# A change to a kernel

A Trainium2 kernel in Tile for eight cores. Each change is traced through the code before it is run; then its result is given, and at the end why.

## The inputs

From the reference program:

~~~python
kernel_name = 'mk_cond_resid_d4_seqx_r2_b9a6c9'
~~~

The reference program's inputs, by name, type and shape, before any split over the cores:

~~~text
x: bfloat16 [128, 128, 2048]
cond_128: bfloat16 [128, 128]
fside_S_0: bfloat16 [128]
L0_cond_weight: bfloat16 [128, 32, 9]
L0_cond_c_weight: bfloat16 [128, 128]
L1_cond_W0: bfloat16 [128, 128]
L1_cond_b0: bfloat16 [128]
L1_cond_W1: bfloat16 [128, 128]
L1_cond_b1: bfloat16 [128]
L1_cond_W2: bfloat16 [128, 8]
L1_cond_b2: bfloat16 [8]
L1_cond_weight: bfloat16 [8, 128, 128, 1]
L1_cond_bias_k: bfloat16 [8, 128]
L2_cond_W0: bfloat16 [128, 128]
L2_cond_b0: bfloat16 [128]
L2_cond_W1: bfloat16 [128, 128]
L2_cond_b1: bfloat16 [128]
L2_cond_W2: bfloat16 [128, 8]
L2_cond_b2: bfloat16 [8]
L2_cond_weight: bfloat16 [8, 128, 128, 1]
L2_cond_bias_k: bfloat16 [8, 128]
L3_cond_weight: bfloat16 [128, 32, 9]
L3_cond_c_weight: bfloat16 [128, 128]
~~~

## The kernel

This version passes the check below.

~~~python
from contextlib import ExitStack
from concourse import bass, mybir
from concourse.libnrt import ArmIdentity, get_dma_mask_from_physical
from concourse.masks import make_identity
NB = 18
NSLOT = 4
NRING = 9
NARMS = 128
L = 2048
H = L // 4
BF = mybir.dt.bfloat16
F32 = mybir.dt.float32
ACTF = mybir.ActivationFunctionType
ALU = mybir.AluOpType
AX = mybir.AxisListType
ET = mybir.EngineType
def input_shard_spec():
    return {}
def _routes():
    arms = [ArmIdentity(k, n=NARMS) for k in range(NARMS)]
    return {a.logical: a for a in arms}
def kernel(tc, ins, outs):
    nc = tc.nc
    out = outs[0]
    x = ins["x"]
    with ExitStack() as es:
        pool = es.enter_context(tc.tile_pool(name="keep", bufs=1))
        pbig = es.enter_context(tc.tile_pool(name="pbig", bufs=6, space=bass.MemoryType.PSUM))
        psml = es.enter_context(tc.tile_pool(name="psml", bufs=2, space=bass.MemoryType.PSUM))
        def ps_small(shape, dt, name):
            return psml.tile(shape, dt, name=name, tag="psml")
        def pbig_tile(name, shape=(128, H), dt=F32):
            return pbig.tile(list(shape), dt, name=name, tag="pbig")
        def sb(name, shape, dt=BF, tag=None):
            return pool.tile(shape, dt, name=name, tag=tag or name)
        def pair(name, shape, dt=BF):
            return [sb(f"{name}{i}", shape, dt) for i in range(2)]
        rbuf = sb("rbuf", [128, NSLOT, 7, L])
        o_ring = [sb(f"o{i}", [128, L]) for i in range(NRING)]
        xn = pair("xn", [128, L])
        X_t = pair("X", [128, 4, 514])
        P_t = pair("P", [128, 4, 514])
        y_t = pair("y", [128, 4, H])
        acc_t = pair("acc", [128, 128], F32)
        acc_odd = sb("acc_odd", [128, 128], F32)
        m0_t = pair("m0", [128, 128])
        m1_t = pair("m1", [128, 128])
        MT_t = pair("MT", [128, 128])
        bm_t = pair("bm", [128, 4], F32)
        ident = sb("ident", [128, 128])
        cond = sb("cond", [128, 128])
        W0 = pair("W0", [128, 128])
        W1 = pair("W1", [128, 128])
        W2 = sb("W2", [128, 2, 8])
        brow = sb("brow", [1, 5, 128])
        b2row = sb("b2row", [1, 2, 8])
        bk = sb("bk", [16, 2, 128])
        wn = pair("wn", [128, 32, 9])
        wp = pair("wp", [128, 16, 32])
        cw = pair("cw", [128, 128])
        wk = pair("wk", [128, 8, 128])
        w2T = sb("w2T", [128, 8, 128])
        Wt = pair("Wt", [128, 12, 128])
        onesb = sb("onesb", [16, 128])
        warm = sb("warm", [1, 8], F32)
        S = sb("S", [128, 4, 32])
        G = sb("G", [128, 4], F32)
        condT = sb("condT", [128, NB])
        bias = sb("bias", [128, 2, NB], F32)
        ex = sb("ex", [128, 2, 2, 8], F32)
        att = sb("att", [128, 2, NB, 8], F32)
        rs = sb("rs", [128, 2, 2], F32)
        bkT = sb("bkT", [128, 2, 8], F32)
        NR = NB - 2
        bv = sb("bv", [128, 2, 2], F32)
        b1v = sb("b1v", [128, NB])
        b2rep = sb("b2rep", [128, 4, NB], F32)
        dg = o_ring[NRING - 1][:].rearrange("p (i k c) -> p i k c", i=2, k=8)
        zeros = o_ring[0]
        ident_sq = ident[:, 0:128]
        def x_at(r):
            return o_ring[r + 3] if r in (2, 3) else xn[r % 2]
        def load_x(r, p, lo=0, hi=L):
            b = p * 2 + r if r < 2 else p * 16 + (r - 2)
            nc.sync.dma_start(
                out=x_at(r)[:, lo:hi], in_=x[bass.ds(b, 1), :, lo:hi].rearrange("o c l -> (o c) l")
            )
        def slot(r):
            return r if r < NRING else 2 + (r - NRING) % (NRING - 2)
        def load_wk(i):
            nc.sync.dma_start(
                out=wk[i][:],
                in_=ins[f"L{i + 1}_cond_weight"][:, :, :, :].rearrange("k o i u -> o k (i u)"),
            )
        phys = _routes()
        mid, edge, head = H // 2, H // 2 + 16, H // 2 + 32
        es.enter_context(tc.manual_schedule())
        nc.vector.memset(zeros[:, 0:128], 0.0)
        nc.vector.memset(bk[:], 0.0)
        nc.scalar.dma_start(out=cond[:], in_=ins["cond_128"][:, :])
        nc.scalar.activation(warm[:], zeros[0:1, 0:8], ACTF.Gelu)
        nc.sync.dma_start(out=wn[0][:], in_=ins["L0_cond_weight"][:, :, :])
        for i in (0, 1):
            nc.scalar.dma_start(out=W0[i][:], in_=ins[f"L{i + 1}_cond_W0"][:, :])
        for i in (0, 1):
            nc.gpsimd.dma_start(out=brow[:, i, :], in_=ins[f"L{i + 1}_cond_b0"][:].unsqueeze(0))
        make_identity(nc, ident_sq)
        for i in (0, 1):
            nc.gpsimd.dma_start(out=brow[:, 2 + i, :], in_=ins[f"L{i + 1}_cond_b1"][:].unsqueeze(0))
        for i in (0, 1):
            nc.gpsimd.dma_start(out=b2row[:, i, :], in_=ins[f"L{i + 1}_cond_b2"][:].unsqueeze(0))
        nc.gpsimd.dma_start(out=brow[:, 4, :], in_=ins["fside_S_0"][:].unsqueeze(0))
        for i in (0, 1):
            nc.gpsimd.dma_start(out=bk[8 * i : 8 * i + 8, i, :], in_=ins[f"L{i + 1}_cond_bias_k"][:, :])
        pid = nc.partition_id()
        load_x(0, pid, 0, 4 * head)
        for i in (0, 1):
            nc.sync.dma_start(out=W1[i][:], in_=ins[f"L{i + 1}_cond_W1"][:, :])
        for i in (0, 1):
            nc.sync.dma_start(out=W2[:, i, :], in_=ins[f"L{i + 1}_cond_W2"][:, :])
        for i, ln in ((0, "L0"), (1, "L3")):
            nc.sync.dma_start(out=cw[i][:], in_=ins[f"{ln}_cond_c_weight"][:, :])
        load_x(0, pid, 4 * head, L)
        load_wk(0)
        nc.sync.dma_start(out=wn[1][:], in_=ins["L3_cond_weight"][:, :, :])
        load_wk(1)
        load_x(1, pid)
        load_x(2, pid)
        nc.vector.memset(onesb[:], 1.0)
        for w in wp:
            nc.vector.memset(w[:, 0:3, :], 0.0)
            nc.vector.memset(w[:, 12:16, :], 0.0)
        for P in X_t + P_t:
            nc.vector.memset(P[:, :, 0:1], 0.0)
            nc.vector.memset(P[:, :, 513:514], 0.0)
        nc.vector.memset(G[:], 0.0)
        for g in range(4):
            nc.vector.memset(G[32 * g : 32 * g + 32, g : g + 1], 1.0)
        def warm_pe(n):
            pz = pbig_tile("pz", (128, 128))
            for _ in range(n):
                nc.tensor.matmul(pz[:], lhsT=zeros[:, 0:128], rhs=zeros[:, 0:128], start=True, stop=True)
        def evac(eng, o, i, b=None):
            if eng == "A":
                if b is None:
                    nc.scalar.copy(o, i)
                else:
                    nc.scalar.activation(o, i, ACTF.Identity, bias=b)
            elif b is None:
                nc.vector.tensor_copy(o, i)
            else:
                nc.vector.tensor_scalar(o, i, b, None, op0=ALU.add)
        def wp_fill(i, eng):
            eng.tensor_copy(wp[i][:, 3:12, :], wn[i][:].rearrange("p c t -> p t c"))
            eng.tensor_tensor(wp[i][:, 7, :], wp[i][:, 7, :], S[:, 0, :], op=ALU.add)
        def conv_weights(i, engs, groups=(0, 4, 8)):
            for a in groups:
                pw = pbig_tile("pw", (128, 4, 128), BF)
                for b in range(4):
                    nc.tensor.transpose(
                        pw[:, b, :],
                        wp[i][:, a + b : a + b + 4, :].rearrange("p t c -> p (t c)"),
                        ident_sq,
                    )
                evac(engs[a // 4], Wt[i][:, a : a + 4, :], pw[:])
        cwT = sb("cwT", [128, 2, 128], tag="wn0")
        def conv_bias_in():
            pc = ps_small([128, 2, 128], BF, "pc")
            for i in (0, 1):
                nc.tensor.transpose(pc[:, i, :], cw[i][:], ident_sq)
            nc.vector.tensor_copy(cwT[:], pc[:])
        def conv_bias():
            pb = ps_small([128, 2, NB], F32, "pb")
            for i in (0, 1):
                nc.tensor.matmul(pb[:, i, :], lhsT=cwT[:, i, :], rhs=condT[:], start=True, stop=False)
                nc.tensor.matmul(
                    pb[:, i, :], lhsT=brow[:, 4, :], rhs=onesb[0:1, 0:NB], start=False, stop=True
                )
            return pb
        def mlp(W, rhs, rows, h):
            ph = ps_small([128, 2, NB], F32, "ph")
            for i in (0, 1):
                nc.tensor.matmul(ph[:, i, :], lhsT=W[i][:], rhs=rhs(i), start=True, stop=False)
                nc.tensor.matmul(
                    ph[:, i, :], lhsT=brow[:, rows + i, :], rhs=onesb[0:1, 0:NB], start=False, stop=True
                )
            nc.scalar.activation(h[:], ph[:], ACTF.Gelu)
        def softmax_first(lg):
            v = lg[:, 0:32].rearrange("p (i r k) -> p i r k", i=2, r=2)
            mx = sb("mx", [128, 2, 2], F32)
            d = sb("d", [128, 2, 2, 8], F32)
            bb = sb("bb", [128, 2, 8], F32)
            nc.vector.tensor_copy(bb[:], lg[:, 32:48].rearrange("p (i k) -> p i k", i=2))
            nc.vector.tensor_tensor(
                d[:], v, bb[:].unsqueeze(2).broadcast_to([128, 2, 2, 8]), op=ALU.add
            )
            nc.vector.tensor_reduce(mx[:], d[:], axis=AX.X, op=ALU.max)
            nc.vector.tensor_tensor(
                d[:], d[:], mx[:].unsqueeze(3).broadcast_to([128, 2, 2, 8]), op=ALU.subtract
            )
            nc.scalar.activation(ex[:, :, 0:2, :], d[:], ACTF.Exp)
        def normalise_first(between):
            sm = sb("sm", [128, 2, 2], F32, tag="mx")
            nc.vector.tensor_reduce(sm[:], ex[:, :, 0:2, :], axis=AX.X, op=ALU.add)
            between[0]()
            nc.vector.reciprocal(rs[:], sm[:])
            between[1]()
            nc.vector.tensor_tensor(
                att[:, :, 0:2, :],
                ex[:, :, 0:2, :],
                rs[:].unsqueeze(3).broadcast_to([128, 2, 2, 8]),
                op=ALU.mult,
            )
        def mix_bias_first(one, two):
            pr = sb("pr", [128, 2, 2, 8], F32, tag="d")
            nc.vector.tensor_tensor(
                pr[:],
                att[:, :, 0:2, :],
                bkT[:].unsqueeze(2).broadcast_to([128, 2, 2, 8]),
                op=ALU.mult,
            )
            one()
            nc.vector.tensor_reduce(bv[:, :, 0:2], pr[:], axis=AX.X, op=ALU.add)
            two()
            return mix_bias_rows(bv[:], 0, 2)
        def mix_bias_rows(src, r0, n):
            nc.vector.tensor_copy(b1v[:, r0 : r0 + n], src[:, 0, :])
            gb = sb(f"gb{r0}", [128, 4, n])
            nc.vector.tensor_tensor(
                gb[:],
                G[:].unsqueeze(2).broadcast_to([128, 4, n]),
                src[:, 1, :].unsqueeze(1).broadcast_to([128, 4, n]),
                op=ALU.mult,
            )
            return gb
        def mix_bias_mm(gb, r0, n):
            p4 = ps_small([128, 4, n], F32, "p4")
            nc.tensor.matmul(p4[:], lhsT=S[:].rearrange("p a b -> p (a b)"), rhs=gb[:], start=True, stop=True)
            nc.vector.tensor_copy(b2rep[:, :, r0 : r0 + n], p4[:])
        def logits_rest(lg):
            for i in (0, 1):
                o = lg[0:NR, 8 * i : 8 * i + 8]
                nc.tensor.matmul(o, lhsT=h2[:, i, 2:NB], rhs=W2[:, i, :], start=True, stop=False)
                nc.tensor.matmul(o, lhsT=onesb[0:1, 0:NR], rhs=b2row[:, i, :], start=False, stop=True)
        aT = sb("aT", [NR, 2, 8])
        def softmax_rest(lg):
            v = lg[0:NR, 0:16].rearrange("p (i k) -> p i k", i=2)
            mx = sb("mxr", [NR, 2], F32)
            d = sb("dr", [NR, 2, 8], F32)
            nc.vector.tensor_reduce(mx[:], v, axis=AX.X, op=ALU.max)
            nc.vector.tensor_tensor(d[:], v, mx[:].unsqueeze(2).broadcast_to([NR, 2, 8]), op=ALU.subtract)
            nc.scalar.activation(d[:], d[:], ACTF.Exp)
            return d
        def normalise_rest(d, between=()):
            def step(n):
                if n < len(between):
                    between[n]()
            sm = sb("smr", [NR, 2], F32, tag="mxr")
            nc.vector.tensor_reduce(sm[:], d[:], axis=AX.X, op=ALU.add)
            step(0)
            rc = sb("rcr", [NR, 2], F32)
            nc.vector.reciprocal(rc[:], sm[:])
            step(1)
            nc.vector.tensor_tensor(aT[:], d[:], rc[:].unsqueeze(2).broadcast_to([NR, 2, 8]), op=ALU.mult)
            step(2)
            big = sb("big", [NR, 2, NR, 8])
            nc.vector.tensor_tensor(
                big[:],
                aT[:].unsqueeze(2).broadcast_to([NR, 2, NR, 8]),
                ident[0:NR, 0:NR].unsqueeze(1).unsqueeze(3).broadcast_to([NR, 2, NR, 8]),
                op=ALU.mult,
            )
            return big
        def spread_rest(big):
            prep = ps_small([128, 2, NR, 8], F32, "prep")
            nc.tensor.matmul(prep[:], lhsT=onesb[0:NR, :], rhs=big[:], start=True, stop=True)
            nc.vector.tensor_copy(att[:, :, 2:NB, :], prep[:])
        atT = sb("atT", [16, NR])
        def spread_bias():
            pat = pbig_tile("pat", (16, NR), BF)
            nc.tensor.transpose(pat[:], aT[:].rearrange("p i k -> p (i k)"), ident[0:NR, 0:NR])
            nc.vector.tensor_copy(atT[:], pat[:])
        def mix_bias_rest(atT):
            pbv = ps_small([128, 2, NR], F32, "pbv")
            for i in (0, 1):
                nc.tensor.matmul(pbv[:, i, :], lhsT=bk[:, i, :], rhs=atT[:], start=True, stop=True)
            return mix_bias_rows(pbv[:], 2, NR)
        def mats_bias_mm(r, o):
            for g in range(4):
                for j in range(4):
                    nc.tensor.matmul(
                        o[32 * j : 32 * j + 32, g : g + 1],
                        lhsT=m1_t[r % 2][:, 32 * g : 32 * g + 32],
                        rhs=b1v[:, r : r + 1],
                        start=True,
                        stop=True,
                    )
        def mats_mm(r, between=None):
            m0, m1, MT, bm = m0_t[r % 2], m1_t[r % 2], MT_t[r % 2], bm_t[r % 2]
            pm = ps_small([128, 132], F32, "pm")
            nc.tensor.matmul(pm[:, 0:128], lhsT=m0[:, 0:128], rhs=m1[:], start=True, stop=True)
            if between is None:
                mats_bias_mm(r, pm[:, 128:132])
                nc.scalar.copy(MT[:], pm[:, 0:128])
                nc.vector.tensor_tensor(bm[:], pm[:, 128:132], b2rep[:, :, r], op=ALU.add)
            else:
                nc.scalar.copy(MT[:], pm[:, 0:128])
                between()
                pmb = pbig_tile("pmb", (128, 4))
                mats_bias_mm(r, pmb[:])
                nc.vector.tensor_tensor(bm[:], pmb[:], b2rep[:, :, r], op=ALU.add)
        def stt_ops(r):
            ops = []
            for k in range(8):
                for i, w in ((0, wk[0]), (1, w2T)):
                    m = (m0_t, m1_t)[i][r % 2][:, 0:128]
                    acc = acc_t[i]
                    def op(i=i, k=k, w=w, m=m, acc=acc):
                        nc.vector.scalar_tensor_tensor(
                            m if k == 7 else acc[:],
                            w[:, k, :],
                            att[:, i, r, k : k + 1],
                            ident_sq if k == 0 else acc[:],
                            op0=ALU.mult,
                            op1=ALU.add,
                        )
                    ops.append(op)
            return ops
        queue = []
        def pop(n):
            for _ in range(min(n, len(queue))):
                queue.pop(0)()
        def poly_g(r, g, eng, lo=0, hi=H):
            ps = pbig_tile("psx")
            xv = x_at(r)[:].rearrange("p (m j) -> p j m", j=4)
            for j in range(4):
                nc.tensor.matmul(
                    ps[32 * j : 32 * j + 32, 0 : hi - lo],
                    lhsT=ident[:, 32 * g : 32 * g + 32],
                    rhs=xv[:, j, lo:hi],
                    start=True,
                    stop=True,
                )
            evac(eng, X_t[r % 2][:, g, 1 + lo : 1 + hi], ps[:, 0 : hi - lo])
        def conv_jp(i, r, jp, eng, lo=0, hi=H, between=None):
            src = (X_t, P_t)[i][r % 2]
            if i == 0:
                dst = y_t[r % 2][:, jp, lo:hi]
            else:
                dst = o_ring[slot(r)][:].rearrange("p (m j) -> p m j", j=4)[:, lo:hi, jp]
            ps = pbig_tile("psc")
            for s in range(3):
                for g in range(4):
                    nc.tensor.matmul(
                        ps[32 * g : 32 * g + 32, 0 : hi - lo],
                        lhsT=Wt[i][:, 4 * s - jp + 3, 32 * g : 32 * g + 32],
                        rhs=src[:, g, s + lo : s + hi],
                        start=s == 0,
                        stop=s == 2,
                    )
            if between is not None:
                between()
            evac(eng, dst, ps[:, 0 : hi - lo], bias[:, i, r : r + 1])
        def mix_g(r, g, eng, lo=0, hi=H):
            y, MT, bm = y_t[r % 2], MT_t[r % 2], bm_t[r % 2]
            ps = pbig_tile("psm")
            for j in range(4):
                nc.tensor.matmul(
                    ps[32 * j : 32 * j + 32, 0 : hi - lo],
                    lhsT=MT[:, 32 * g : 32 * g + 32],
                    rhs=y[:, j, lo:hi],
                    start=True,
                    stop=True,
                )
            evac(eng, P_t[r % 2][:, g, 1 + lo : 1 + hi], ps[:, 0 : hi - lo], bm[:, g : g + 1])
        def body(r, hi):
            def conv_in(jps):
                if r + 1 < hi:
                    for jp in jps:
                        conv_jp(0, r + 1, jp, "ADAA"[jp])
            for g in range(4):
                mix_g(r, g, "ADAA"[g])
                if g == 1:
                    pop(5)
            conv_in((0, 1))
            pop(3)
            for jp in range(4):
                conv_jp(1, r, jp, "ADAA"[jp])
                if jp == 1:
                    pop(5)
            conv_in((2,))
            pop(16)
            conv_in((3,))
            if r + 1 < hi:
                mats_mm(r + 1)
            if r + 2 < hi:
                for g in range(4):
                    poly_g(r + 2, g, "ADAA"[g])
                if r + 4 < hi:
                    load_x(r + 4, pid)
                queue.extend(stt_ops(r + 2))
        def body_half(r):
            for g in range(4):
                mix_g(r, g, "ADAD"[g])
            pop(3)
            conv_jp(0, r + 1, 0, "A")
            for lo in (0, mid):
                for jp in range(4):
                    conv_jp(1, r, jp, "AADA"[jp], lo, lo + mid)
                    if jp == 1:
                        pop(4)
            pop(16)
            for jp in range(1, 4):
                conv_jp(0, r + 1, jp, "ADAA"[jp])
            mats_mm(r + 1)
            for g in range(4):
                poly_g(r + 2, g, "ADAA"[g])
            load_x(r + 4, pid)
            queue.extend(stt_ops(r + 2))
        warm_pe(13)
        for g in range(4):
            q = slice(32 * g, 32 * g + 32)
            nc.vector.tensor_copy(S[q, :, :], ident[q, q].unsqueeze(1).broadcast_to([32, 4, 32]))
        wp_fill(0, nc.vector)
        pt = ps_small([128, 128], BF, "pt")
        nc.tensor.transpose(pt[:], cond[:], ident_sq)
        nc.vector.tensor_copy(condT[:, 0:2], pt[:, bass.ds(pid * 2, 2)])
        nc.vector.tensor_copy(condT[:, 2:NB], pt[:, bass.ds(pid * 16, 16)])
        warm_pe(5)
        h1 = sb("h1", [128, 2, NB])
        h2 = sb("h2", [128, 2, NB])
        lo0, lo1, lo2, lo3 = (0, head), (0, edge), (0, edge), (0, mid)
        hi0, hi1, hi2, hi3 = (head, H), (edge, H), (edge, H), (mid, H)
        def P(r, w, engs, gs=range(4)):
            for g in gs:
                poly_g(r, g, engs[g], *w)
        def C(r, w, engs, jps=range(4)):
            for jp in jps:
                conv_jp(0, r, jp, engs[jp], *w)
        def M(r, w, engs):
            for g in range(4):
                mix_g(r, g, engs[g], *w)
        def V(r, w, engs, at=None):
            for jp in range(4):
                conv_jp(1, r, jp, engs[jp], *w)
                if at and jp in at:
                    at[jp]()
        conv_weights(0, "D", (0,))
        mlp(W0, lambda i: condT[:], 0, h1)
        conv_weights(0, "-D", (4,))
        P(0, lo0, "AD", (0, 1))
        mlp(W1, lambda i: h1[:, i, :], 2, h2)
        nc.scalar.activation(warm[:], onesb[0:1, 0:8], ACTF.Exp)
        conv_weights(0, "--D", (8,))
        lg = ps_small([128, 48], F32, "lg")
        first = lg[:, 0:32].rearrange("p (i r k) -> p i r k", i=2, r=2)
        for i in (0, 1):
            for r in (0, 1):
                nc.tensor.matmul(
                    first[:, i, r, :],
                    lhsT=h2[:, i, r : r + 1].broadcast_to([128, 128]),
                    rhs=W2[:, i, :],
                    start=True,
                    stop=True,
                )
        nc.tensor.matmul(
            lg[:, 32:48], lhsT=onesb[0:1, :], rhs=b2row[:].rearrange("p i k -> p (i k)"), start=True, stop=True
        )
        softmax_first(lg)
        conv_bias_in()
        P(0, lo0, "--DA", (2, 3))
        P(0, hi0, "AAAA")
        pb = conv_bias()
        halves = [(i, k) for i in (0, 1) for k in range(8)]
        def diag(sel, eng, r=0, dst=dg):
            for i, k in sel:
                e = ex[:, i, r, k : k + 1]
                o = dst[:, i, k, :] if r == 0 else dst[:, k, :]
                if eng == "A":
                    nc.scalar.activation(o, ident_sq, ACTF.Copy, scale=e)
                else:
                    v = nc.vector if eng == "D" else nc.gpsimd
                    v.tensor_scalar(o, ident_sq, e, None, op0=ALU.mult)
        nsem = 7 * NSLOT + NSLOT + 1 + 35
        cc = es.enter_context(
            tc.collective(replica_groups=[list(range(8))], shared_outs=[rbuf[:]], sems=nsem)
        )
        diag(halves[14:16], "P")
        wp_fill(1, nc.gpsimd)
        diag(halves[13:14], "P")
        tmp = o_ring[NRING - 2][:, 0:1024].rearrange("p (k c) -> p k c", k=8)
        nc.gpsimd.tensor_tensor(
            tmp, wk[0][:], ex[:, 0, 1, :].unsqueeze(2).broadcast_to([128, 8, 128]), op=ALU.mult
        )
        nc.gpsimd.tensor_tensor(tmp[:, 0:4], tmp[:, 0:4], tmp[:, 4:8], op=ALU.add)
        nc.gpsimd.tensor_tensor(tmp[:, 0:2], tmp[:, 0:2], tmp[:, 2:4], op=ALU.add)
        nc.gpsimd.tensor_tensor(acc_t[0][:], tmp[:, 0], tmp[:, 1], op=ALU.add)
        diag(halves[0:3], "D")
        nc.vector.tensor_copy(bias[:], pb[:])
        diag(halves[3:9], "D")
        C(0, lo1, "AAAA")
        paa = ps_small([128, 128], F32, "paa")
        for k in range(8):
            nc.tensor.matmul(paa[:], lhsT=dg[:, 0, k, :], rhs=wk[0][:, k, :], start=k == 0, stop=k == 7)
        pk = ps_small([128, 16], F32, "pk")
        for i in (0, 1):
            nc.tensor.matmul(pk[:], lhsT=bk[:, i, :], rhs=ident[0:16, 0:16], start=i == 0, stop=i == 1)
        normalise_first([lambda k=k: diag(halves[k : k + 1], "D") for k in (9, 10)])
        diag(halves[11:13], "D")
        def fold(pa, i, r, m):
            nc.vector.scalar_tensor_tensor(
                m[:, 0:128], pa[:], rs[:, i, r : r + 1], ident_sq, op0=ALU.mult, op1=ALU.add
            )
        fold(paa, 0, 0, m0_t[0])
        nc.vector.tensor_copy(bkT[:], pk[:].rearrange("p (i k) -> p i k", i=2))
        pab = pbig_tile("pab", (128, 128))
        for k in range(8):
            nc.tensor.matmul(pab[:], lhsT=wk[1][:, k, :], rhs=dg[:, 1, k, :], start=k == 0, stop=k == 7)
        gb0 = mix_bias_first(lambda: fold(pab, 1, 0, m1_t[0]), lambda: None)
        conv_weights(1, "AD", (0, 4))
        def fill():
            conv_weights(1, "--A", (8,))
            mix_bias_mm(gb0, 0, 2)
        mats_mm(0, fill)
        q, qe = mid // 2, mid // 2 + 16
        M(0, (0, qe), "ADAD")
        lg2 = ps_small([128, 16], F32, "lg2")
        logits_rest(lg2)
        C(0, hi1, "A", (0,))
        V(0, (0, q), "ADAD")
        M(0, (qe, edge), "ADAD")
        C(0, hi1, "-A", (1,))
        dr = softmax_rest(lg2)
        C(0, hi1, "--D", (2,))
        V(0, (q, mid), "ADAD")
        big = normalise_rest(dr)
        C(0, hi1, "---A", (3,))
        for a in (0, 4):
            pw = pbig_tile("pw2", (128, 4, 128), BF)
            for b in range(4):
                nc.tensor.transpose(pw[:, b, :], wk[1][:, a + b, :], ident_sq)
            evac("DA"[a // 4], w2T[:, a : a + 4, :], pw[:])
        M(0, hi2, "ADAD")
        P(1, lo0, "AAAA")
        nc.vector.scalar_tensor_tensor(
            m0_t[1][:, 0:128], acc_t[0][:], rs[:, 0, 1:2], ident_sq, op0=ALU.mult, op1=ALU.add
        )
        def second_op(k):
            acc = (acc_t[1], acc_odd)[k % 2]
            a1 = att[:, 1, 1, k : k + 1]
            if k == 1:
                nc.vector.tensor_scalar(acc[:], w2T[:, k, :], a1, None, op0=ALU.mult)
            else:
                nc.vector.scalar_tensor_tensor(
                    acc[:], w2T[:, k, :], a1, ident_sq if k == 0 else acc[:], op0=ALU.mult, op1=ALU.add
                )
        for k in range(3):
            second_op(k)
        second_op(3)
        V(0, hi3, "AAAA", {2: lambda: [second_op(k) for k in range(4, 8)]})
        nc.vector.tensor_tensor(m1_t[1][:, 0:128], acc_t[1][:], acc_odd[:], op=ALU.add)
        queue.extend(stt_ops(2))
        def half_round(r, fill):
            C(r, lo1, "AAAA" if r > 1 else "ADAD")
            pop(16 if r > 1 else 0)
            mats_mm(r)
            if r > 1:
                queue.extend(stt_ops(r + 1))
            fill[0]()
            M(r, lo2, "ADAD")
            fill[1]()
            C(r, hi1, "AA", (0, 1))
            pop(1)
            V(r, lo3, "AADA", {1: lambda: pop(1), 3: lambda: pop(3)})
            C(r, hi1, "--AD", (2, 3))
            fill[2]()
            M(r, hi2, "ADAD")
            pop(3)
            fill[3]()
            V(r, hi3, "AADA", {1: lambda: pop(3), 3: lambda: pop(3)})
        ctx = {}
        half_round(
            1,
            [
                lambda: (P(1, hi0, "AA", (0, 1)), spread_rest(big), spread_bias()),
                lambda: (P(1, hi0, "--AA", (2, 3)), pop(2)),
                lambda: (ctx.update(gb=mix_bias_rest(atT)), P(2, (0, H), "A", (0,))),
                lambda: (mix_bias_mm(ctx["gb"], 2, NR), P(2, (0, H), "-ADA", (1, 2, 3))),
            ],
        )
        recv = [cc.sems[7 * k : 7 * k + 7] for k in range(NSLOT)]
        credit = cc.sems[7 * NSLOT : 8 * NSLOT]
        done = cc.sems[8 * NSLOT]
        early = cc.sems[8 * NSLOT + 1 :]
        pre = [early[7 * k : 7 * k + 7] for k in range(5)]
        cols = [slice(0, L // 2), slice(L // 2, L)]
        qcols = [slice(0, L // 4), slice(L // 4, L // 2)]
        def parts(r):
            s = r % NSLOT
            if r == 0:
                return [(qcols[0], pre[0]), (qcols[1], pre[4]), (cols[1], recv[0])]
            if r < 6:
                return [(cols[0], pre[s]), (cols[1], recv[s])]
            return [(slice(0, L), recv[s])]
        def stores(r):
            if r > 0:
                return [(p, c, [sems]) for c, sems in parts(r) for p in range(r > 1, 8)]
            a, b, h = parts(0)
            first = [(p, (a, b)[k]) for p, k in ((0, 0), (1, 0), (2, 0), (0, 1), (3, 0), (1, 1), (2, 1))]
            rest = [(p, cols[0], [a[1], b[1]]) for p in range(4, 8)]
            whole = [(p, h[0], [h[1]]) for p in range(8)]
            return [(p, c, [sems]) for p, (c, sems) in first] + rest + [(3, b[0], [b[1]])] + whole
        def exchange(lo, hi, first, last):
            for arm in tc.SwitchCoreId(engines=[ET.Pool, ET.SP], n=NARMS):
                rank = arm.logical % 8
                base = arm.logical - rank
                root = phys[base]
                if rank != 0:
                    mask = get_dma_mask_from_physical(int(arm), int(root))
                    for r in range(lo, hi):
                        s = r % NSLOT
                        if r >= NSLOT:
                            cc.wait_inc(credit[s], 1, block_collective=True)
                        for c, sems in parts(r):
                            cc.remote_dma(
                                rbuf[:, s, rank - 1, c],
                                o_ring[slot(r)][:, c],
                                remote_sem=sems[rank - 1],
                                pid=root.pa.pnc,
                                routing_id=root.pa.rid,
                                dma_engine_mask=mask,
                            )
                    continue
                peers = [phys[base + p] for p in range(1, 8)]
                incs = [bin(get_dma_mask_from_physical(int(q), int(arm))).count("1") for q in peers]
                sent = 0
                for r in range(first, last):
                    s = r % NSLOT
                    for p, c, sems in stores(r):
                        if p == 0:
                            nc.sync.dma_start(out=out[r, :, c], in_=o_ring[r][:, c])
                            continue
                        b = 2 * p + r if r < 2 else 16 * p + r - 2
                        for sem in sems:
                            cc.wait_inc(sem[p - 1], incs[p - 1], acquire=[rbuf[:, s, p - 1, c]])
                        nc.sync.dma_start(out=out[b, :, c], in_=rbuf[:, s, p - 1, c])
                    if r + NSLOT < NB:
                        for p, q in enumerate(peers):
                            m = get_dma_mask_from_physical(int(arm), int(q))
                            cc.remote_sem_update(
                                credit[s],
                                pid=q.pa.pnc,
                                routing_id=q.pa.rid,
                                dma_engine_mask=m & -m,
                                release=[rbuf[:, s, p, :]],
                                local_sem=done,
                            )
                            sent += 1
                if sent:
                    cc.wait_inc(done, sent, block_collective=True)
        cut = NRING
        with tc.If(pid > 0):
            load_x(3, pid)
            load_x(4, pid)
            load_x(5, pid)
            for r in (2, 3):
                half_round(
                    r,
                    [
                        lambda: P(r + 1, (0, H), "A", (0,)),
                        lambda: pop(2),
                        lambda: P(r + 1, (0, H), "-A", (1,)),
                        lambda: P(r + 1, (0, H), "--DA", (2, 3)),
                    ],
                )
            load_x(6, pid)
            C(4, (0, H), "AA", (0, 1))
            pop(16)
            mats_mm(4)
            C(4, (0, H), "--DA", (2, 3))
            P(5, (0, H), "ADAA")
            load_x(7, pid)
            queue.extend(stt_ops(5))
            for r in range(4, 6):
                body_half(r)
            for r in range(6, cut):
                body(r, NB)
        exchange(0, cut, 0, 0)
        last = cut + NRING - 2
        with tc.If(pid > 0):
            for r in range(cut, last):
                body(r, NB)
        exchange(cut, last, 0, 0)
        with tc.If(pid > 0):
            for r in range(last, NB):
                body(r, NB)
        exchange(last, NB, 0, NB)
~~~

## The check

Each version is built for the chip and then run in the instruction-level simulator with its race detector on. The run must end, and the outputs must be finite and agree with the reference within bounds. A version can fail by a data race, a semaphore race, a deadlock, NaN or inf, wrong values, a read of memory that it has not written, or a refusal by the build. The simulator fills memory that was never written with NaN and refuses most reads of bytes that still belong to an earlier tile. Tile gives a tile its slot at its first write; tiles of one tag take their slots in the order in which the code first writes them, while other ready work may be reordered; a deadlock over slots is found when the kernel is built. The race detector takes semaphore waits and drains, with what follows from them, as order. Queue order serves between TensorE's matmuls and transposes, except in the row-tile case below; on another engine it does not order a compute instruction's write after an earlier compute instruction's read, whatever the distance. It also counts as data races, when nothing orders them, two engines on one PSUM bank and 32-partition quadrant, reads included; two matmuls from different row tiles of one tiling mode into one bank and quadrant; and two Pool instructions in which different Q7 cores both read or both write the same 16 partitions, the cores being counted from each operand's start partition. A wait on an engine's compute instruction covers its earlier compute instructions. Most reads of SBUF or PSUM bytes last written under another tensor's name are refused, padding included.

## Change 1, to the kernel above

~~~diff
--- before.py
+++ after.py
@@ -404,13 +404,14 @@
                 mix_g(r, g, "ADAD"[g])
             pop(3)
             conv_jp(0, r + 1, 0, "A")
+            conv_jp(0, r + 1, 1, "D")
             for lo in (0, mid):
                 for jp in range(4):
                     conv_jp(1, r, jp, "AADA"[jp], lo, lo + mid)
                     if jp == 1:
                         pop(4)
             pop(16)
-            for jp in range(1, 4):
+            for jp in range(2, 4):
                 conv_jp(0, r + 1, jp, "ADAA"[jp])
             mats_mm(r + 1)
             for g in range(4):
@@ -560,30 +561,34 @@
         V(0, hi3, "AAAA", {2: lambda: [second_op(k) for k in range(4, 8)]})
         nc.vector.tensor_tensor(m1_t[1][:, 0:128], acc_t[1][:], acc_odd[:], op=ALU.add)
         queue.extend(stt_ops(2))
-        def half_round(r, fill):
-            C(r, lo1, "AAAA" if r > 1 else "ADAD")
-            pop(16 if r > 1 else 0)
+        def half_round(r, fill, started=False):
+            C(r, lo1, "AAAA" if started else "ADAD", range(1, 4) if started else range(4))
+            pop(16)
+            fill[0]()
             mats_mm(r)
             if r > 1:
                 queue.extend(stt_ops(r + 1))
-            fill[0]()
+            fill[1]()
             M(r, lo2, "ADAD")
-            fill[1]()
-            C(r, hi1, "AA", (0, 1))
+            fill[2]()
+            pop(2)
+            C(r, hi1, "-A", (1,))
             pop(1)
-            V(r, lo3, "AADA", {1: lambda: pop(1), 3: lambda: pop(3)})
+            V(r, lo3, "AADA", {1: lambda: pop(1)})
             C(r, hi1, "--AD", (2, 3))
-            fill[2]()
+            pop(3)
+            fill[3]()
             M(r, hi2, "ADAD")
             pop(3)
-            fill[3]()
+            fill[4]()
             V(r, hi3, "AADA", {1: lambda: pop(3), 3: lambda: pop(3)})
         ctx = {}
         half_round(
             1,
             [
-                lambda: (P(1, hi0, "AA", (0, 1)), spread_rest(big), spread_bias()),
-                lambda: (P(1, hi0, "--AA", (2, 3)), pop(2)),
+                lambda: None,
+                lambda: P(1, hi0, "AADA"),
+                lambda: (spread_rest(big), spread_bias(), C(1, hi1, "A", (0,))),
                 lambda: (ctx.update(gb=mix_bias_rest(atT)), P(2, (0, H), "A", (0,))),
                 lambda: (mix_bias_mm(ctx["gb"], 2, NR), P(2, (0, H), "-ADA", (1, 2, 3))),
             ],
@@ -668,13 +673,15 @@
                     r,
                     [
                         lambda: P(r + 1, (0, H), "A", (0,)),
-                        lambda: pop(2),
+                        lambda: C(r, hi1, "A", (0,)),
                         lambda: P(r + 1, (0, H), "-A", (1,)),
                         lambda: P(r + 1, (0, H), "--DA", (2, 3)),
+                        lambda: C(r + 1, lo1 if r < 3 else (0, H), "A", (0,)),
                     ],
+                    r > 2,
                 )
             load_x(6, pid)
-            C(4, (0, H), "AA", (0, 1))
+            C(4, (0, H), "-A", (1,))
             pop(16)
             mats_mm(4)
             C(4, (0, H), "--DA", (2, 3))
~~~

### Trace

1. Hunks in order.
 - `body_half`: `conv_jp(0, r + 1, 1, "D")` moves ahead of the two-half output convolutions and the later range becomes `range(2, 4)`. It touches `y_t`, `X_t` and the pbig tag.
 - `half_round`: gains `started`, makes `pop(16)` unconditional, calls five fills instead of four, moves conv jp 0 of the high part into a fill, and shifts pops. It touches `queue`, `acc_t`, `m0_t`, `m1_t`, `att`.
 - Round 1 fills: `P(1, hi0, ...)` becomes fill 1, and `spread_rest(big)`, `spread_bias()` move to fill 2. It touches psml, pbig, `att`, `atT`, `X_t[1]`.
 - Rounds 2 and 3: fills grow to five, jp 0 moves into fills 1 and 4, and `r > 2` is passed as `started`.
 - After that loop: `C(4, ...)` drops jp 0.

2. `body_half`, r = 4 then 5. Is jp 1 still computed once, and does it read complete data? For r = 4 the early calls are jp 0 and 1 of round 5, the late ones jp 2 and 3, so four in all. `X_t[1]` for round 5 was filled by `P(5, (0, H), "ADAA")` before the loop. For r = 5, round 6 was filled by `poly_g(r + 2, ...)` at r = 4. The destination `y_t[(r+1)%2]` is the other parity from the one `mix_g(r, ...)` reads. Its last reader was the mix of round r - 1, emitted earlier, and Tile orders that write after the read. Coverage is complete.

3. Arity and coverage of the five fills. Round 1's list has entries 0 to 4: None, `P(1, hi0)`, spread plus C, `mix_bias_rest` plus P, `mix_bias_mm` plus P. Rounds 2 and 3 have P, C, P, P, C. Each `fill[0]` to `fill[4]` exists. The lambdas read the loop's `r` when called, inside the same iteration, so late binding does no harm.

4. Is any conv column dropped or done twice?
 - Round 1: `started` is False, so C over lo1 = (0, 272) runs jp 0 to 3; over hi1 = (272, 512), fill 2 gives jp 0, then `"-A"` gives 1, then `"--AD"` gives 2 and 3.
 - Round 2: all four low, high jp 0 by fill 1.
 - Round 3: low jp 0 by round 2's fill 4 (`lo1 if r < 3`), low 1 to 3 by `range(1, 4)`, high as before.
 - Round 4: jp 0 by round 3's fill 4 over (0, H), jp 1 by `C(4, (0, H), "-A", (1,))`, then 2 and 3.
 The engine strings index correctly: `"-A"[1]` is A, `"A"[0]` is A.

5. Does round 1's low convolution have its input? lo1 reads `src[:, g, s + lo : s + hi]`, up to column 273. `P(1, lo0)` wrote columns 1 to 288, since head is 288. `P(1, hi0, "AADA")` in fill 1 writes the rest before fill 2's C over hi1. `M(1, lo2)` reads `y` over (0, 272), which the low C wrote. These close in program order, which Tile turns into waits.

6. Early jp 0 in round 2's fill 4: `conv_jp(0, 3, 0, "A", 0, 272)` reads `X_t[1]` of round 3. The groups are g = 0 by fill 0, g = 1 by fill 2, g = 2 and 3 by fill 3, all earlier than fill 4. Its destination `y_t[1]` was last read by `M(1, hi2)`. The same holds for round 4 on `X_t[0]`. The code order settles it.

7. The pop at round 1. What stands in `queue` at that point? Immediately before the `def`, `queue.extend(stt_ops(2))` puts 16 closures there: k = 0 to 7 for i = 0 and 1. The first lines of the round are
 `C(r, lo1, ...)`
 `pop(16)`
 so with r = 1 all 16 closures are issued there. The old line was `pop(16 if r > 1 else 0)`, which issued none, and the first two came in the old fill 1, after the old fill 0 had called `spread_rest(big)`.

8. What do those closures read? Each is `scalar_tensor_tensor` with scalar `att[:, i, r, k : k + 1]`, here `att[:, i, 2, k]`. Question: who has written slot 2 of `att`'s third dimension by now? `normalise_first` writes `att[:, :, 0:2, :]` only. The sole other writer is `spread_rest`, `nc.vector.tensor_copy(att[:, :, 2:NB, :], prep[:])`, and it is now called by round 1's fill 2, after pop(16), fill 0, `mats_mm(1)`, fill 1 and `M(1, lo2)`.

9. Can the tracing or the scheduling put the writer first? Closures are traced when popped, so the read is recorded before the copy. Tile follows program-order accesses: the read of `att[:, 0, 2, 0]` precedes any write of those bytes, and the later copy is made to wait for the read. The code enters `tc.manual_schedule()` as well. Nothing can bring the write ahead of the read.

10. Concretely, the first popped op is i = 0, k = 0: `acc_t[0] = wk[0][:, 0, :] * att[:, 0, 2, 0] + ident`. `att` has a tag of its own in the `bufs=1` pool, and its slot exists from `normalise_first`. Bytes of r = 2 in that slot are never-written memory, which the simulator holds as NaN. If that read were let through, `acc_t[0]` becomes NaN, and k = 7 puts NaN into `m0_t[0]` and `m1_t[0]`, which `mats_mm(2)` multiplies into `MT_t[0]`. There is no second computation of round 2's matrices: in round 2, pop(16) finds an empty queue.

11. Does popping early also disturb other operands? `acc_t[0]` was last read by the fold into `m0_t[1]`, and `acc_t[1]` by the add into `m1_t[1]`; both are emitted earlier on VectorE. `m0_t[0]` and `m1_t[0]` were used by `mats_mm(0)`, long before. `w2T` is filled. So only `att` is wrong.

12. Remaining places. `spread_rest` takes a psml tile `prep`, after `mats_mm(1)`'s `pm`, whose readers (MT copy and bm add) are emitted right there; the next psml users are `pbv` and `p4`. `b2rep` and `b1v` for r = 2 onward are written in fills 3 and 4, before `mats_mm(2)`. `mats_mm(1)` uses `b1v[:, 1]` and `b2rep[:, :, 1]`, from `mix_bias_first`. No slot cycle shows. The exchange code is untouched.

13. Weighing. One fault is certain on every schedule: the unconditional `pop(16)` at round 1 reads `att[:, i, 2, k]` before `spread_rest` writes it. The first symptom should be the read of unwritten memory itself; NaN in `m0_t[0]` and in outputs would come after it. The Trainium skill does not say how such a read is reported. The forecast is a failure by a read of never-written memory.

Verdict before the run: it reads memory that it has not written, or goes out of bounds (chance of passing: 3 in 100).

### Result

The version read memory that it had not written, or went out of bounds.

~~~text
concourse.bass_interp.WorkerFailure: Worker process crashed during simulation: 1 (exit code 1), 2 (exit code 1), 3 (exit code 1), 4 (exit code 1), 5 (exit code 1), 6 (exit code 1), 7 (exit code 1), 8 (exit code 1)
Worker 1 raised RuntimeError: Attempt to read data for sbuf tensor att_160 (id: 63) accessed memory that's uninitialized
(The other workers' errors are in this exception's `raised`, and on stderr.)
~~~

## Trying a fix

Step 7 already finds this fault and step 8 supplies its missing writer. The message names `att_160`, the tile `att`, on all eight workers: round 1 precedes the `pid > 0` branch, and its `pop(16)` reads `att[:, i, 2, k]`. The ops must stay queued until `spread_rest(big)` in fill 2.

~~~diff
--- before.py
+++ after.py
@@ -564,5 +564,5 @@
         def half_round(r, fill, started=False):
             C(r, lo1, "AAAA" if started else "ADAD", range(1, 4) if started else range(4))
-            pop(16)
+            pop(16 if r > 1 else 0)
             fill[0]()
             mats_mm(r)
~~~

Round 1 now issues none of the 16 ops before `spread_rest(big)`. The later pops, 2, 1, 1, 3, 3, 3 and 3, sum to 16, so `m0_t[0]` and `m1_t[0]` are complete before `mats_mm(2)`. Rounds 2 and 3 drain their own 16 in the same way. The convolution columns are each covered once. The remaining risk is a fault in the moved evacuations that the early stop hid; none shows in the code. Chance of passing: 91 in 100.

The patched version passed the check.

The run confirms that the guard removes the unwritten read; it was not on a chip. The patch cures the fault and gives up only the early pop in round 1. Deleting that `pop(16)` would serve as well, since rounds 2 and 3 reach it with an empty queue. The try's "on all eight workers" is too wide: eight crashed, but the printed error naming the tensor is worker 1's.

## Why change 1 failed

The rule comes from the code: a queued closure reads what stands written where it is popped. Tile keeps a traced read before a later write of the same bytes. The starting kernel guarded the first pop with `r > 1`, and its first `pop(2)` followed `spread_rest` in the old `fill[0]`.

A chip would be harmed too (not run): leftover SBUF bytes would scale the weights in `m0_t[0]` and `m1_t[0]`, nothing recomputes them before `mats_mm(2)`, which uses them on the cores with pid > 0.

The trace in hindsight. The forecast was right. Steps 7 and 8 decided it, and step 9 shut the escape through reordering. Step 10's empty queue at round 2's pop holds.

One detail of step 12 needs correcting: `mix_bias_first` writes `b1v[:, 1]` but not `b2rep[:, :, 1]`, which `mix_bias_mm(gb0, 0, 2)` writes in the `fill` given to `mats_mm(0)`. That too comes before `mats_mm(1)`, so the finding stands. The result settles how such a read surfaces, which step 13 left open: the simulator refuses it as uninitialized, before any NaN reaches an output. The clean findings of steps 2 to 6 and 12 fit the patched version, which keeps those lines.

To carry over. When a change moves the pops of a closure queue or makes one unconditional, list what the queue holds at each pop, and check that the writer of every slice those closures read is called earlier.
